# A change to a kernel

A Trainium2 kernel in raw Bass. Each change is traced through the code before it is run; then its result is given, and at the end why.

## The inputs

From the reference program:

~~~python
kernel_name = 'mk_prb_d1_jaxref_r2_8f7a01'
_drawn_inputs = setup_inputs
def setup_inputs(seed: int=0):
    np.random.seed(seed)
    _w = jnp.asarray
    def _L0_attn_setup():
        import jax, jax.numpy as jnp
        import numpy as np
        import math
        N_HEADS = 16
        DIM = 512
        B, S = (2, 1024)
        def _split_heads(x, n_heads):
            b, s, d = x.shape
            dh = d // n_heads
            return x.reshape(b, s, n_heads, dh).transpose(0, 2, 1, 3)
        key = jax.random.key(seed)
        ks = jax.random.split(key, 9)
        std = 0.02
        inp = {'query': jax.random.normal(ks[0], (B, S, DIM), dtype=jnp.float32), 'mask': jnp.ones((B, S), dtype=jnp.int64), 'q_w': jax.random.normal(ks[1], (DIM, DIM), dtype=jnp.float32) * std, 'q_b': jnp.zeros((DIM,), dtype=jnp.float32), 'k_w': jax.random.normal(ks[2], (DIM, DIM), dtype=jnp.float32) * std, 'k_b': jnp.zeros((DIM,), dtype=jnp.float32), 'v_w': jax.random.normal(ks[3], (DIM, DIM), dtype=jnp.float32) * std, 'v_b': jnp.zeros((DIM,), dtype=jnp.float32), 'out_w': jax.random.normal(ks[4], (DIM, DIM), dtype=jnp.float32) * std, 'out_b': jnp.zeros((DIM,), dtype=jnp.float32)}
        return inp
    _L0_attn_in = _L0_attn_setup()
    def _L0_ffn_setup():
        import jax, jax.numpy as jnp
        import numpy as np
        D_MODEL = 512
        key = jax.random.key(seed)
        k_x, k_w, k_a1, k_a2 = jax.random.split(key, 4)
        x = jax.random.normal(k_x, (4, 1024, D_MODEL), dtype=jnp.float32)
        weight = jax.random.normal(k_w, (D_MODEL, D_MODEL), dtype=jnp.float32) * 0.02
        aux_weight1 = jax.random.normal(k_a1, (D_MODEL, D_MODEL), dtype=jnp.float32) * 0.02
        aux_weight2 = jax.random.normal(k_a2, (D_MODEL, D_MODEL), dtype=jnp.float32) * 0.02
        bias = jnp.zeros((D_MODEL,), dtype=jnp.float32)
        return {'x': x, 'weight': weight, 'aux_weight1': aux_weight1, 'aux_weight2': aux_weight2, 'bias': bias}
    _L0_ffn_in = _L0_ffn_setup()
    _d = {'L0_attn_query': _L0_attn_in['query'], 'L0_attn_mask': _L0_attn_in['mask'], 'L0_attn_q_w': _L0_attn_in['q_w'], 'L0_attn_q_b': _L0_attn_in['q_b'], 'L0_attn_k_w': _L0_attn_in['k_w'], 'L0_attn_k_b': _L0_attn_in['k_b'], 'L0_attn_v_w': _L0_attn_in['v_w'], 'L0_attn_v_b': _L0_attn_in['v_b'], 'L0_attn_out_w': _L0_attn_in['out_w'], 'L0_attn_out_b': _L0_attn_in['out_b'], 'L0_ffn_weight': _L0_ffn_in['weight'], 'L0_ffn_aux_weight1': _L0_ffn_in['aux_weight1'], 'L0_ffn_aux_weight2': _L0_ffn_in['aux_weight2'], 'L0_ffn_bias': _L0_ffn_in['bias']}
    _x0 = _d['L0_attn_query']
    _d['L0_attn_query'] = jax.random.normal(jax.random.fold_in(jax.random.key(seed), 1), (4, 2048, 512), dtype=_x0.dtype)
    del _x0
    return _d
def setup_inputs(seed=0):
    import zlib
    import numpy as np
    out = dict(_drawn_inputs(seed))
    spreads = {'L0_attn_q_b': (0.0, 0.8),
     'L0_attn_k_b': (0.0, 2.0),
     'L0_attn_v_b': (0.0, 0.315),
     'L0_attn_out_b': (0.0, 0.1),
     'L0_ffn_bias': (0.0, 0.1)}
    factors = {'L0_attn_q_w': 8.0, 'L0_attn_k_w': 8.0, 'L0_attn_v_w': 8.0}
    for name, (base, spread) in spreads.items():
        noise = np.random.default_rng([zlib.crc32(name.encode()), seed]).standard_normal(out[name].shape)
        drawn = base * np.exp(spread * noise) if base else spread * noise
        out[name] = jnp.asarray(drawn.astype(out[name].dtype))
    for name, factor in factors.items():
        out[name] = (out[name] * factor).astype(out[name].dtype)
    return out
~~~

## The kernel

This version passes the check below. Parts that the changes do not touch are left out, as marked.

~~~python
from contextlib import ExitStack
import concourse.bass as bass
from concourse import mybir
F32 = mybir.dt.float32
F32R = mybir.dt.float32r
ACT = mybir.ActivationFunctionType
ALU = mybir.AluOpType
AX = mybir.AxisListType
P = 128
BATCH, SEQ, DIM = 4, 2048, 512
HEADS = 16
DH = DIM // HEADS
CT = DIM // P
BLK = 512
JT = BLK // P
BLOCKS = BATCH * SEQ // BLK
TB = SEQ // BLK
EPS = 1e-5
SCALE = float(DH) ** -0.5
DMA = 16
PRIME = 16
KT = SEQ // P
QT = SEQ // P
QB = SEQ // BLK
ALL_HEADS = BATCH * HEADS
GROUP = 4
# ... lines 27 to 58 stand in the diff
        sem = lambda name: own.enter_context(nc.semaphore(name))
        raw = {n: sb(f"raw_{n}", [P, CT, DIM]) for n in ("a1", "w", "a2", "q", "k", "v", "o")}
        a1_t, w_t, m1 = sb("a1_t", [P, CT, DIM]), sb("w_t", [P, CT, DIM]), sb("m1", [P, CT, DIM])
        o_hi, o_lo = sb("o_hi", [P, CT, DIM], F32R), sb("o_lo", [P, CT, DIM], F32R)
        bank = own.enter_context(nc.psum_tensor("w_bank", [P, 8, BLK], F32))
        loaded = {n: sem(f"loaded_{n}") for n in raw}
        ident_ready, bank_ready, high_ready, bank_free = sem("ident_ready"), sem("bank_ready"), sem("high_ready"), sem("bank_free")
        small_loaded, wo_stored = sem("small_loaded"), sem("wo_stored")
# ... lines 67 to 72 left out
        high = lambda n: o_hi if n == "o" else keep["w_hi"][:, split.get(n, 3)]
        low = lambda n: o_lo if n == "o" else keep["w_lo"][:, split.get(n, 3)]
# ... lines 75 to 86 left out
        def _(pool):
            nc.gpsimd.memset(keep["ident"][:], 0.0).then_inc(ident_ready, 1)
# ... lines 89 to 94 left out
        def _(act):
# ... lines 96 to 101 left out
            for i in splits:
                act.wait_ge(bank_ready, i + 1)
                _, n, c = banks[i]
                nc.scalar.activation(high(n)[:, c], bank[:, i % 8], ACT.Copy).then_inc(high_ready, 1)
            act.wait_ge(small_loaded, 5 * DMA)
        @block.vector
        def _(dve):
            for i, (_, n, c) in enumerate(banks):
# ... lines 110 to 112 left out
                else:
                    dve.wait_ge(high_ready, splits.index(i) + 1)
# ... lines 115 to 117 left out
        def _(pe):
            pe.wait_ge(ident_ready, 2)
            for i, (kind, n, c) in enumerate(banks):
                if i >= 8:
                    pe.wait_ge(bank_free, i - 7)
                if kind == "turn":
                    if c == 0:
                        pe.wait_ge(loaded[n], DMA)
                    for r in range(CT):
                        last = nc.tensor.transpose(bank[:, i % 8, r * P:(r + 1) * P], raw[n][:, r, c * P:(c + 1) * P],
                                                   keep["ident"][:])
                else:
                    left, right = (a1_t, raw["a2"]) if kind == "m1" else (w_t, m1)
                    if c == 0:
                        pe.wait_ge(bank_free, first_m1 if kind == "m1" else first_m1 + CT)
                        if kind == "m1":
                            pe.wait_ge(loaded["a2"], DMA)
                    for r in range(CT):
                        last = nc.tensor.matmul(bank[:, i % 8], left[:, r, c * P:(c + 1) * P], right[:, r],
                                                start=(r == 0), stop=(r == CT - 1))
                last.then_inc(bank_ready, 1)
def three_passes(nc, out, left_hi, left_lo, right_hi, right_lo):
    for c in range(CT):
        for n, (a, b) in enumerate(((left_hi, right_hi), (left_hi, right_lo), (left_lo, right_hi))):
            last = nc.tensor.matmul(out, a(c), b(c), start=(c == 0 and n == 0), stop=(c == CT - 1 and n == 2))
# ... lines 143 to 150 left out
def build_project(nc, x, dram, keep, first):
    with ExitStack() as own:
        sb = lambda name, shape, dt=F32: own.enter_context(nc.sbuf_tensor(name, shape, dt))
        sem = lambda name: own.enter_context(nc.semaphore(name))
# ... lines 155 to 160 left out
        turned = own.enter_context(nc.psum_tensor("turned", [P, CT, BLK], F32))
        RING = 4
        proj = own.enter_context(nc.psum_tensor("proj", [P, RING, BLK], F32))
        x_loaded = [sem("x_loaded0"), sem("x_loaded1")]
        stats_ready, mean_ready, var_ready, rstd_ready = sem("stats_ready"), sem("mean_ready"), sem("var_ready"), sem("rstd_ready")
        xn_ready, turned_ready, xt_hi_ready, xt_lo_ready = sem("xn_ready"), sem("turned_ready"), sem("xt_hi_ready"), sem("xt_lo_ready")
        proj_ready, hi_ready, proj_free = sem("proj_ready"), sem("hi_ready"), sem("proj_free")
        tanh_ready, half_y, y_ready = sem("tanh_ready"), sem("half_y"), sem("y_ready")
        qk_stored = [sem("q_stored"), sem("k_stored")]
        v_stored, y_stored = sem("v_stored"), sem("y_stored")
        UNITS = 2 * CT + 2 * JT
# ... lines 172 to 179 left out
        def _(sp):
# ... lines 181 to 189 left out
            def body(n, par, ahead):
                for t, names in enumerate((("q_hi", "q_lo"), ("k_hi", "k_lo"))):
                    sp.wait_ge(proj_free, PRIME + n * UNITS + CT * (t + 1))
                    sp.dma_start(channels(dram[names[0]], n), qk_hi[:, t].bitcast(F32)).then_inc(qk_stored[t], DMA)
                    sp.dma_start(channels(dram[names[1]], n), qk_lo[:, t].bitcast(F32)).then_inc(qk_stored[t], DMA)
                sp.wait_ge(proj_free, PRIME + n * UNITS + 2 * CT + JT)
                sp.dma_start(tokens(dram["v"], n), v_out[:]).then_inc(v_stored, DMA)
                sp.wait_ge(y_ready, n * JT + JT)
                sp.dma_start(tokens(dram["y"], n), y_out[:]).then_inc(y_stored, DMA)
                if ahead:
                    sp.dma_start(x_in[:, par], tokens(x, n + 2)).then_inc(x_loaded[par], DMA)
# ... lines 201 to 214 left out
        def _(pool):
# ... lines 216 to 218 left out
            def body(n, par, ahead):
                if ahead:
                    deviation(n + 1, 1 - par)
                for j in range(JT):
                    pool.wait_ge(tanh_ready, n * JT + j + 1)
                    nc.gpsimd.tensor_tensor(y_out[:, j], y_out[:, j], x_in[:, par, j], ALU.add).then_inc(half_y, 1)
                    pool.wait_ge(half_y, n * JT + j + 1)
                    nc.gpsimd.tensor_tensor(y_out[:, j], y_out[:, j], keep["row_bias"][:, 2], ALU.add).then_inc(y_ready, 1)
# ... lines 227 to 229 left out
        def _(act):
            act.sem_inc(hi_ready, PRIME)
            def turn_high(n, par):
                for c in range(CT):
                    act.wait_ge(turned_ready, n * CT + c + 1)
                    nc.scalar.activation(xt_hi[:, par, c], turned[:, c], ACT.Copy).then_inc(xt_hi_ready, 1)
            def body(n, par, ahead):
                for t in range(2):
                    act.wait_ge(qk_stored[t], PRIME + n * (2 * DMA))
                    for g in range(CT):
                        u = t * CT + g
                        act.wait_ge(proj_ready, n * UNITS + u + 1)
                        nc.scalar.activation(qk_hi[:, t, g], proj[:, u % RING], ACT.Identity,
                                             bias=keep["qk_bias"][:, t, g:g + 1]).then_inc(hi_ready, 1)
                if ahead:
                    turn_high(n + 1, 1 - par)
                for j in range(JT):
                    act.wait_ge(proj_free, PRIME + n * UNITS + 2 * CT + JT + j + 1)
                    nc.scalar.activation(y_out[:, j], y_out[:, j], ACT.Tanh).then_inc(tanh_ready, 1)
# ... lines 249 to 251 left out
        def _(dve):
            dve.sem_inc(proj_free, PRIME)
            dve.sem_inc(xn_ready, PRIME)
            def moments(n, par):
                dve.wait_ge(x_loaded[par], PRIME + DMA * (n // 2 + 1))
                for j in range(JT):
                    last = nc.vector.bn_stats(stats[:, j], x_in[:, par, j])
                last.then_inc(stats_ready, 1)
            def aggregate(n):
                for j in range(JT):
                    last = nc.vector.bn_aggr(mean_var[:, j], stats[:, j])
                last.then_inc(mean_ready, 1)
                dve.wait_ge(mean_ready, n + 1)
                nc.vector.tensor_scalar(rstd[:], mean_var[:, :, 1], EPS, None, ALU.add).then_inc(var_ready, 1)
            def normalize(n, par):
                dve.wait_ge(rstd_ready, n + 1)
                for j in range(JT):
                    last = nc.vector.tensor_scalar(xn[:, j], x_in[:, par, j], mean_var[:, j, 0:1], rstd[:, j:j + 1],
                                                   ALU.subtract, ALU.mult)
                last.then_inc(xn_ready, 1)
# ... lines 272 to 276 left out
            def body(n, par, ahead):
                for u in range(2 * CT):
                    t, g = divmod(u, CT)
                    if u == CT and ahead:
                        moments(n + 1, 1 - par)
                        dve.wait_ge(stats_ready, n + 2)
                    dve.wait_ge(hi_ready, PRIME + n * (2 * CT) + u + 1)
                    nc.vector.scalar_tensor_tensor(qk_lo[:, t, g], proj[:, u % RING], keep["qk_bias"][:, t, g:g + 1],
                                                   qk_hi[:, t, g].bitcast(F32), ALU.add,
                                                   ALU.subtract).then_inc(proj_free, 1)
                    if u == CT and ahead:
                        aggregate(n + 1)
                    if u == CT + 1 and ahead:
                        normalize(n + 1, 1 - par)
                if ahead:
                    turn_low(n + 1, 1 - par)
                for j in range(JT):
                    if j == 0:
                        dve.wait_ge(v_stored, PRIME + n * DMA)
                    u = 2 * CT + j
                    dve.wait_ge(proj_ready, n * UNITS + u + 1)
                    nc.vector.tensor_tensor(v_out[:, j], proj[:, u % RING], keep["row_bias"][:, 0],
                                            ALU.add).then_inc(proj_free, 1)
                for j in range(JT):
                    if j == 0:
                        dve.wait_ge(y_stored, PRIME + n * DMA)
                    u = 2 * CT + JT + j
                    dve.wait_ge(proj_ready, n * UNITS + u + 1)
                    nc.vector.tensor_tensor(y_out[:, j], proj[:, u % RING], keep["row_bias"][:, 1],
                                            ALU.add).then_inc(proj_free, 1)
# ... lines 307 to 313 left out
        def _(pe):
            w_hi, w_lo = keep["w_hi"], keep["w_lo"]
            def turn(n, par):
                pe.wait_ge(xn_ready, PRIME + n + 1)
                for c in range(CT):
                    for j in range(JT):
                        last = nc.tensor.transpose(turned[:, c, j * P:(j + 1) * P], xn[:, j, c * P:(c + 1) * P],
                                                   keep["ident"][:])
                    last.then_inc(turned_ready, 1)
            def body(n, par, ahead):
                pe.wait_ge(xt_lo_ready, n * CT + CT)
                x_hi = lambda c: xt_hi[:, par, c]
                x_lo = lambda c: xt_lo[:, par, c]
                for u in range(2 * CT):
                    t, g = divmod(u, CT)
                    pe.wait_ge(proj_free, PRIME + n * UNITS + u - RING + 1)
                    three_passes(nc, proj[:, u % RING], lambda c: w_hi[:, t, c, g * P:(g + 1) * P],
                                 lambda c: w_lo[:, t, c, g * P:(g + 1) * P], x_hi, x_lo).then_inc(proj_ready, 1)
                if ahead:
                    turn(n + 1, 1 - par)
                for u in range(2 * CT, UNITS):
                    t, j = divmod(u - 2 * CT, JT)
                    pe.wait_ge(proj_free, PRIME + n * UNITS + u - RING + 1)
                    three_passes(nc, proj[:, u % RING], lambda c: x_hi(c)[:, j * P:(j + 1) * P],
                                 lambda c: x_lo(c)[:, j * P:(j + 1) * P], lambda c: w_hi[:, 2 + t, c],
                                 lambda c: w_lo[:, 2 + t, c]).then_inc(proj_ready, 1)
            turn(0, 0)
            pairs(pe, body, True)
def build_attend(nc, dram, out, first):
    with ExitStack() as own:
        sb = lambda name, shape, dt=F32: own.enter_context(nc.sbuf_tensor(name, shape, dt))
        ps = lambda name, shape: own.enter_context(nc.psum_tensor(name, shape, F32))
        sem = lambda name: own.enter_context(nc.semaphore(name))
        q_st = [first["q_stack"]] + [sb(f"q_stack{r}", [P, SEQ], F32R) for r in range(1, GROUP)]
        k_st = [first["k_stack"]] + [sb(f"k_stack{r}", [P, SEQ], F32R) for r in range(1, GROUP)]
# ... lines 349 to 355 stand in the diff
        pv_copy = [sb(f"pv_copy{s}", [P, BLK]) for s in range(2)]
# ... lines 357 to 364 stand in the diff
        head_loaded = [first["loaded"]] + [sem(f"head_loaded{r}") for r in range(1, GROUP)]
        row_loaded = [sem(f"row_loaded{r}") for r in range(GROUP)]
        scores_ready, probs_ready, tile_used = sem("scores_ready"), sem("probs_ready"), sem("tile_used")
# ... lines 368 to 374 stand in the diff
        tiled = lambda t: t[:].rearrange("p (c t) -> p c t", c=CT)
# ... lines 376 to 382 stand in the diff
        ctx_loaded, y_loaded = [sem("ctx_loaded0"), sem("ctx_loaded1")], [sem("y_loaded0"), sem("y_loaded1")]
        hi_ready, lo_ready, bank_ready, res_ready = sem("ctx_hi_ready"), sem("ctx_lo_ready"), sem("out_bank_ready"), sem("res_ready")
        stored = [sem("stored0"), sem("stored1")]
        HEAD_DMAS = 7
        CTX_DMAS = QB
        def heads(eng, body):
            with eng.Fori(0, ALL_HEADS // GROUP - 1) as i:
                after = eng.snap(i + 1)
                for r in range(GROUP):
                    body(i * GROUP + r, r, GROUP, after * GROUP + (r + 1 - GROUP))
            for r in range(GROUP):
                body(ALL_HEADS - GROUP + r, r, GROUP - 1 - r, ALL_HEADS - GROUP + r + 1)
        def block_pairs(eng, body):
            with eng.Fori(1, BLOCKS // 2 - 1) as i:
                for par in range(2):
                    body(i * 2 + par, par, True)
# ... lines 399 to 402 left out
        def _(sp):
            for s in (*head_loaded, *row_loaded, *context_stored, *stored):
                sp.sem_inc(s, PRIME)
            def load(h, r):
                load_head(sp, dram, h, q_st[r], k_st[r], v_sb[r], head_loaded[r])
            def load_row(h, r):
                sp.wait_ge(max_row_ready, h + 1)
                sp.dma_start(q_st[r][MROW:MROW + 1, :].bitcast(F32), max_row[:].bitcast(F32)).then_inc(row_loaded[r], DMA)
            def spread_ratios(h, r):
                sp.wait_ge(sums_copied, PRIME + h + 1)
                sp.dma_start(dram["sums"][r % 2:r % 2 + 1, :].rearrange("o (q t) -> (o q) t", q=QB),
                             sum_copy[r % 2][0:P:DH, :]).then_inc(sums_stored, DMA)
                sp.wait_ge(sums_stored, h * DMA + DMA)
                sp.dma_start(sums_col[:], dram["sums"][r % 2:r % 2 + 1, :].rearrange("o (p c) -> (o p) c", p=P)
                             ).then_inc(sums_loaded, DMA)
                sp.wait_ge(recip_ready, h + 1)
                sp.dma_start(dram["ratio"][r % 2:r % 2 + 1, :].rearrange("o (p c) -> (o p) c", p=P),
                             ratio_col[:]).then_inc(ratio_stored, DMA)
                sp.wait_ge(ratio_stored, h * DMA + DMA)
                for q in range(QB):
                    row = dram["ratio"][r % 2:r % 2 + 1, q * BLK:(q + 1) * BLK]
                    sp.dma_start(ratio[q * DH:(q + 1) * DH, :], row.broadcast_to([DH, BLK])).then_inc(ratio_loaded, DMA)
            def store(h, r):
                sp.wait_ge(context_ready, PRIME + h + 1)
                for q in range(QB):
                    sp.dma_start(dram["ctx"][bass.ds(h * DH, DH), q * BLK:(q + 1) * BLK],
                                 ctx_out[r % 2][q * DH:(q + 1) * DH, :]).then_inc(context_stored[r % 2], DMA)
            def load_context(n, par):
                src = dram["ctx"][bass.ds((n // TB) * DIM, DIM), bass.ds((n % TB) * BLK, BLK)]
                sp.dma_start(ctx_in[par], src.rearrange("(c p) t -> p c t", p=P)).then_inc(ctx_loaded[par], DMA)
            tokens = lambda t, n: t[bass.ds(n * BLK, BLK), :].rearrange("(j p) c -> p j c", p=P)
            def load_y(n, par):
                sp.dma_start(y_in[par], tokens(dram["y"], n)).then_inc(y_loaded[par], DMA)
            def store_result(n, par):
                sp.wait_ge(res_ready, PRIME + n * JT + JT)
                sp.dma_start(tokens(out, n), res[par]).then_inc(stored[par], DMA)
# ... lines 439 to 448 stand in the diff
                        load_context(n + 2, n)
                    load_y(1, 1)
                    store_result(0, 0)
                    load_y(2, 0)
                spread_ratios(h, r)
                store(h, r)
                if not isinstance(h, int):
                    load(h + GROUP, r)
                elif more == 2:
                    sp.dma_start(wo_hi[:].bitcast(F32), dram["wo_hi"].rearrange("(r p) c -> p r c", p=P)).then_inc(w_loaded, DMA)
                    sp.dma_start(wo_lo[:].bitcast(F32), dram["wo_lo"].rearrange("(r p) c -> p r c", p=P)).then_inc(w_loaded, DMA)
                    for n in range(2):
                        load_context(n, n)
                elif more == 1:
                    load_y(0, 0)
            heads(sp, body)
            store_result(1, 1)
            load_y(3, 1)
            for s in context_stored:
                sp.wait_ge(s, PRIME + CTX_DMAS * DMA * ALL_HEADS // 2)
# ... lines 469 to 473 left out
                if ahead:
                    load_y(n + 2, par)
            block_pairs(sp, output)
            for s in stored:
                sp.wait_ge(s, PRIME + DMA * BLOCKS // 2)
# ... lines 479 to 484 stand in the diff
            nc.gpsimd.affine_select(out=ident[:], in_=ident[:], compare_op=ALU.not_equal, fill=1.0, base=0,
                                    pattern=[[-1, P]], channel_multiplier=1).then_inc(consts_ready, 1)
# ... lines 487 to 504 stand in the diff
            for s in (probs_ready, pv_copied, sums_copied):
                act.sem_inc(s, PRIME)
            def exps(h, kt):
                for q in range(QB):
                    if q == 0:
                        act.wait_ge(tile_used, PRIME + h * KT + kt - PROBS + 1)
# ... lines 511 to 526 stand in the diff
                nc.scalar.activation(ctx_hi[par], ctx_in[par], ACT.Copy).then_inc(hi_ready, 1)
            for kt in range(CUT):
                exps(0, kt)
# ... lines 530 to 547 stand in the diff
            block_pairs(act, lambda n, par, ahead: high(n + 2, par) if ahead else None)
# ... lines 549 to 619 stand in the diff
                                        ALU.subtract).then_inc(lo_ready, 1)
            def results(n, par):
                dve.wait_ge(y_loaded[par], (n // 2) * DMA + DMA)
                dve.wait_ge(stored[par], PRIME + (n // 2) * DMA)
                for j in range(JT):
# ... lines 625 to 630 stand in the diff
                    low(n + 1, 1 - par)
                results(n, par)
            block_pairs(dve, output)
        @block.tensor
        def _(pe):
            pe.sem_inc(tile_used, PRIME)
            pe.sem_inc(sums_ready, PRIME)
            def max_scores(s, r, k):
# ... lines 639 to 654 stand in the diff
                for q in range(QB):
                    last = nc.tensor.matmul(bank[q * DH:(q + 1) * DH, :], left, right[:, q * BLK:(q + 1) * BLK],
                                            start=start, stop=stop)
                return last
# ... lines 659 to 725 stand in the diff
                    pe.wait_ge(res_ready, PRIME + n * JT + j - JT + 1)
                    three_passes(nc, out_banks[j], lambda c: ctx_hi[par][:, c, j * P:(j + 1) * P],
                                 lambda c: ctx_lo[par][:, c, j * P:(j + 1) * P], lambda c: wo_hi[:, c],
                                 lambda c: wo_lo[:, c]).then_inc(bank_ready, 1)
            heads(pe, body)
# ... lines 731 to 738 stand in the diff
    x, out = x.flatten_outer_dims(), out.flatten_outer_dims()
    scratch = lambda name, shape: nc.dram_tensor(name, shape, F32, kind="Internal").ap()
    dram = {n: scratch(f"s_{n}", [BATCH * DIM, SEQ]) for n in ("q_hi", "q_lo", "k_hi", "k_lo", "ctx")}
    dram |= {n: scratch(f"s_{n}", [BATCH * SEQ, DIM]) for n in ("v", "y")}
    dram |= {n: scratch(f"s_{n}", [DIM, DIM]) for n in ("wo_hi", "wo_lo")}
    dram |= {n: scratch(f"s_{n}", [2, SEQ]) for n in ("sums", "ratio")}
    with ExitStack() as outer, ExitStack() as ctx:
        sb = lambda name, shape, dt=F32: outer.enter_context(nc.sbuf_tensor(name, shape, dt))
        first = {
            "q_stack": sb("q_stack0", [P, SEQ], F32R), "k_stack": sb("k_stack0", [P, SEQ], F32R),
            "v_head": sb("v_head0", [P, KT, DH]), "loaded": outer.enter_context(nc.semaphore("head_loaded0")),
        }
        sb = lambda name, shape, dt=F32: ctx.enter_context(nc.sbuf_tensor(name, shape, dt))
        keep = {
            "ident": sb("ident", [P, P]), "ones": sb("ones", [P, DH]), "power": sb("power", [P, JT]),
# ... lines 754 to 780 left out
~~~

## The check

Each version is built for the chip and then run in the instruction-level simulator with its race detector on. The run must end, and the outputs must be finite and agree with the reference within bounds. A version can fail by a data race, a semaphore race, a deadlock, NaN or inf, wrong values, a read of memory that it has not written, or a refusal by the build. The simulator fills memory that was never written with NaN and refuses most reads of bytes that still belong to an earlier tile.

## Change 1, to the kernel above

~~~diff
--- before.py
+++ after.py
@@ -27,32 +27,36 @@
 ROWS = 3 * DH
 MROW = ROWS
 PROBS = 8
-ST_BANKS = 3
-SM_BANKS = 3
+BANKS = 3
 UNITS = KT * QB
-TURN_ROUND = 44
 PER_TILE = UNITS // KT
-AHEAD = 3
-TURN_UNIT = PER_TILE
-POOL_TILES = list(range(11))
-DVE_TILES = [11, 12, 13]
-POOL_SUM_KT, DVE_SUM_KT = 2, 5
-CUT = 6
+AHEAD = 4
+TURN_SLOT = 8
+RECIP_UNIT = 48
+CUT = 4
+DIRECT = [2, 5, 8, 11, 14]
+POOL_TILES = [kt for kt in range(KT) if kt not in DIRECT]
 POOL_ADDS = len(POOL_TILES) - 1
-DVE_CHUNKS = QB * (len(DVE_TILES) - 1)
+SCALE_ADD = 6
 PACK = SEQ // P
-SUM_WORK = {8: 0, 10: 1, 12: 2, 14: 3, 20: 4, 22: 5, 25: 6, 29: 7}
-RECIP_UNIT, SCALE_UNIT = 16, 34
-def place(u):
-    return u % 3 if u < TURN_ROUND else (UNITS - 2 - u) % 3
-def read_before(u):
-    return next(v for v in range(u - 1, u - UNITS, -1) if place(v % UNITS) == place(u)) + 1
-assert UNITS == 64 and ST_BANKS == SM_BANKS == 3
-assert min(u + 1 - read_before(u) for u in range(UNITS)) == 2
+def sm_slot(k):
+    return k if k < TURN_SLOT else k + 1
+def sm_place(slot):
+    return slot % BANKS
+def sm_units_before(k):
+    if sm_slot(k) < BANKS:
+        return (-1, 0, 0)[k]
+    old = sm_slot(k) - BANKS
+    return old + 1 if old < TURN_SLOT else old
+def st_slot(u):
+    return u + (u >= 22) + (u >= 44)
+def st_place(u):
+    return st_slot(u) % BANKS
+def st_units_before(u):
+    return next(v for v in range(u - 1, u - UNITS, -1) if st_place(v % UNITS) == st_place(u)) + 1
+assert UNITS == 64 and sm_slot(UNITS - 1) == 64 and st_slot(UNITS - 1) == 65
 def adds_after(kt):
     return max(1, POOL_TILES.index(kt))
-def chunks_after(kt):
-    return QB * max(1, DVE_TILES.index(kt))
 def build_weights(nc, ctx, w, dram, keep):
     with ExitStack() as own:
         sb = lambda name, shape, dt=F32: own.enter_context(nc.sbuf_tensor(name, shape, dt))
@@ -349,7 +353,6 @@
         v_sb = [first["v_head"]] + [sb(f"v_head{r}", [P, KT, DH]) for r in range(1, GROUP)]
         probs = [sb(f"probs{s}", [P, SEQ]) for s in range(PROBS)]
         pool_sum = [sb(f"pool_sum{s}", [P, SEQ]) for s in range(2)]
-        dve_sum = sb("dve_sum", [P, SEQ])
         ones, ident = sb("ones_att", [P, DH]), sb("ident_att", [P, P])
         part_max, row_max = sb("part_max", [P, UNITS]), sb("row_max", [P, QT])
         max_row = sb("max_row", [QT, P], F32R)
@@ -357,8 +360,8 @@
         sum_copy = [sb(f"sum_copy{s}", [P, BLK]) for s in range(2)]
         sums_col, ratio_col, ratio = sb("sums_col", [P, PACK]), sb("ratio_col", [P, PACK]), sb("ratio", [P, BLK])
         ctx_out = [sb(f"ctx_out{s}", [P, BLK]) for s in range(2)]
-        st_bank = ps("st_bank", [P, ST_BANKS, BLK])
-        sm_bank = ps("sm_bank", [P, SM_BANKS, BLK])
+        st_bank = ps("st_bank", [P, BANKS, BLK])
+        sm_bank = ps("sm_bank", [P, BANKS, BLK])
         pv_bank = ps("pv_bank", [P, BLK])
         sum_bank = ps("sum_bank", [P, BLK])
         consts_ready, ident_zero = sem("consts_ready"), sem("ident_zero")
@@ -368,7 +371,7 @@
         max_scores_ready, max_scores_read = sem("max_scores_ready"), sem("max_scores_read")
         row_max_ready, turned_ready, max_row_ready = sem("row_max_ready"), sem("max_turned"), sem("max_row_ready")
         pool_added, sums_ready, recip_ready, context_ready = sem("pool_added"), sem("sums_ready"), sem("recip_ready"), sem("context_ready")
-        pv_copied, sums_copied, dve_added = sem("pv_copied"), sem("sums_copied"), sem("dve_added")
+        pv_copied, sums_copied = sem("pv_copied"), sem("sums_copied")
         sums_stored, sums_loaded, ratio_stored, ratio_loaded = sem("sums_stored"), sem("sums_loaded"), sem("ratio_stored"), sem("ratio_loaded")
         context_stored = [sem("context_stored0"), sem("context_stored1")]
         wo_hi, wo_lo = sb("wo_hi_sb", [P, CT, DIM], F32R), sb("wo_lo_sb", [P, CT, DIM], F32R)
@@ -376,7 +379,7 @@
         ctx_in = [tiled(q_st[0]).bitcast(F32), tiled(k_st[0]).bitcast(F32)]
         y_in = [tiled(pool_sum[0]), tiled(q_st[3]).bitcast(F32)]
         ctx_hi, ctx_lo = [tiled(q_st[2]), tiled(q_st[1])], [tiled(k_st[2]), tiled(k_st[1])]
-        res = [tiled(probs[DVE_TILES[0] % PROBS]), tiled(probs[DVE_TILES[1] % PROBS])]
+        res = [tiled(probs[DIRECT[2] % PROBS]), tiled(probs[DIRECT[3] % PROBS])]
         out_banks = [sm_bank[:, 0], sm_bank[:, 1], sm_bank[:, 2], st_bank[:, 0]]
         assert len(out_banks) == JT and BLK == DIM
         w_loaded = sem("wo_loaded")
@@ -439,10 +442,9 @@
             for h in range(1, GROUP):
                 load(h, h)
             load_row(0, 0)
-            load_row(1, 1)
             def body(h, r, more, following):
-                if more >= 2:
-                    load_row(following + 1, (r + 2) % GROUP)
+                if more >= 1:
+                    load_row(following, (r + 1) % GROUP)
                 if more == 0:
                     for n in range(2):
                         sp.wait_ge(lo_ready, n + 1)
@@ -479,6 +481,7 @@
         @block.gpsimd
         def _(pool):
             pool.sem_inc(pool_added, PRIME)
+            pool.sem_inc(context_ready, PRIME)
             nc.gpsimd.memset(ident[:], 0.0).then_inc(ident_zero, 1)
             nc.gpsimd.memset(ones[:], 1.0).then_inc(consts_ready, 1)
             pool.wait_ge(ident_zero, 1)
@@ -487,18 +490,28 @@
             for r in range(GROUP):
                 pool.wait_ge(consts_ready, 2 + r)
                 nc.gpsimd.memset(k_st[r][MROW:MROW + 1, :].bitcast(F32), 1.0).then_inc(consts_ready, 1)
+            def add(h, r, i):
+                total, kt = pool_sum[r % 2], POOL_TILES[i + 1]
+                if i == 0:
+                    pool.wait_ge(sums_ready, PRIME + h - 1)
+                pool.wait_ge(probs_ready, PRIME + h * UNITS + QB * (kt + 1))
+                one = probs[POOL_TILES[0] % PROBS] if i == 0 else total
+                if i:
+                    pool.wait_ge(pool_added, PRIME + h * POOL_ADDS + i)
+                nc.gpsimd.tensor_tensor(total[:], one[:], probs[kt % PROBS][:], ALU.add).then_inc(pool_added, 1)
+            def scale(h, r):
+                pool.wait_ge(pv_copied, PRIME + h + 1)
+                pool.wait_ge(ratio_loaded, h * (QB * DMA) + QB * DMA)
+                pool.wait_ge(context_stored[r % 2], PRIME + (h // 2) * (CTX_DMAS * DMA))
+                nc.gpsimd.tensor_tensor(ctx_out[r % 2][:], pv_copy[r % 2][:], ratio[:], ALU.mult).then_inc(context_ready, 1)
+            for i in range(POOL_ADDS):
+                add(0, 0, i)
             def body(h, r, more, following):
-                total = pool_sum[r % 2]
-                for i, kt in enumerate(POOL_TILES[1:]):
-                    if i == 0:
-                        pool.wait_ge(sums_ready, PRIME + h - 1)
-                    pool.wait_ge(probs_ready, PRIME + h * (KT * QB) + QB * (kt + 1))
-                    if i == 0:
-                        one = probs[POOL_TILES[0] % PROBS]
-                    else:
-                        pool.wait_ge(pool_added, PRIME + h * POOL_ADDS + i)
-                        one = total
-                    nc.gpsimd.tensor_tensor(total[:], one[:], probs[kt % PROBS][:], ALU.add).then_inc(pool_added, 1)
+                for i in range(POOL_ADDS):
+                    if i == SCALE_ADD:
+                        scale(h, r)
+                    if more >= 1:
+                        add(following, (r + 1) % GROUP, i)
             heads(pool, body)
         @block.scalar
         def _(act):
@@ -511,16 +524,18 @@
                         old, back = ((kt - PROBS), 0) if kt >= PROBS else (kt - PROBS + KT, 1)
                         if old in POOL_TILES:
                             act.wait_ge(pool_added, PRIME + h * POOL_ADDS - back * POOL_ADDS + adds_after(old))
-                        if old in DVE_TILES:
-                            act.wait_ge(dve_added, PRIME + h * DVE_CHUNKS - back * DVE_CHUNKS + chunks_after(old))
-                    act.wait_ge(scores_ready, h * (KT * QB) + kt * QB + q + 1)
+                    act.wait_ge(scores_ready, h * UNITS + kt * QB + q + 1)
                     nc.scalar.activation(probs[kt % PROBS][:, q * BLK:(q + 1) * BLK],
-                                         st_bank[:, place(kt * QB + q)], ACT.Exp,
+                                         st_bank[:, st_place(kt * QB + q)], ACT.Exp,
                                          scale=SCALE).then_inc(probs_ready, 1)
             def copy_bank(h, r, bank, copies, ready, value, copied):
                 act.wait_ge(ready, value)
                 act.wait_ge(context_ready, PRIME + h - 1)
                 nc.scalar.activation(copies[r % 2][:], bank[:], ACT.Copy).then_inc(copied, 1)
+            def copy_pv(h, r):
+                copy_bank(h, r, pv_bank, pv_copy, tile_used, PRIME + h * KT + KT, pv_copied)
+            def copy_sums(h, r):
+                copy_bank(h, r, sum_bank, sum_copy, sums_ready, PRIME + h + 1, sums_copied)
             def high(n, par):
                 act.wait_ge(ctx_loaded[par], (n // 2) * DMA + DMA)
                 act.wait_ge(res_ready, PRIME + n * JT - JT)
@@ -530,18 +545,19 @@
             def body(h, r, more, following):
                 for kt in range(CUT, KT):
                     exps(h, kt)
-                if more == 0:
+                if more:
+                    for kt in range(CUT):
+                        exps(following, kt)
+                        if kt == 1:
+                            copy_pv(h, r)
+                        if kt == 3:
+                            copy_sums(h, r)
+                else:
                     act.wait_ge(context_ready, PRIME + h)
                     high(0, 0)
-                for kt in range(CUT):
-                    if more:
-                        exps(h + 1, kt)
-                    if kt == 0:
-                        copy_bank(h, r, pv_bank, pv_copy, tile_used, PRIME + h * KT + KT, pv_copied)
-                        if more == 0:
-                            high(1, 1)
-                    if kt == DVE_SUM_KT:
-                        copy_bank(h, r, sum_bank, sum_copy, sums_ready, PRIME + h + 1, sums_copied)
+                    copy_pv(h, r)
+                    high(1, 1)
+                    copy_sums(h, r)
             heads(act, body)
             for n in range(2, 4):
                 high(n, n % 2)
@@ -549,71 +565,33 @@
         @block.vector
         def _(dve):
             dve.sem_inc(max_scores_read, PRIME)
-            dve.sem_inc(context_ready, PRIME)
             dve.sem_inc(res_ready, PRIME)
             dve.sem_inc(row_max_ready, PRIME)
             def negate(s):
                 dve.wait_ge(turned_ready, s + 1)
-                nc.vector.tensor_scalar(max_row[:], sum_bank[0:QT, 0:P], -1.0, None,
+                nc.vector.tensor_scalar(max_row[:], sm_bank[0:QT, sm_place(TURN_SLOT), 0:P], -1.0, None,
                                         ALU.mult).then_inc(max_row_ready, 1)
-            def work(kind, n, h, r):
-                if kind == "add":
-                    i, q = divmod(n, QB)
-                    cols = slice(q * BLK, (q + 1) * BLK)
-                    kt = DVE_TILES[i + 1]
-                    if n == 0:
-                        dve.wait_ge(sums_ready, PRIME + h)
-                    if q == 0:
-                        dve.wait_ge(probs_ready, PRIME + h * UNITS + QB * (kt + 1))
-                    if i and q == 0:
-                        dve.wait_ge(dve_added, PRIME + h * DVE_CHUNKS + i * QB)
-                    one = probs[DVE_TILES[0] % PROBS] if i == 0 else dve_sum
-                    nc.vector.tensor_tensor(dve_sum[:, cols], one[:, cols], probs[kt % PROBS][:, cols],
-                                            ALU.add).then_inc(dve_added, 1)
-                elif kind == "recip":
-                    dve.wait_ge(sums_loaded, h * DMA + DMA)
-                    nc.vector.reciprocal(ratio_col[:], sums_col[:]).then_inc(recip_ready, 1)
-                else:
-                    dve.wait_ge(ratio_loaded, h * (QB * DMA) + QB * DMA)
-                    dve.wait_ge(context_stored[r % 2], PRIME + (h // 2) * (CTX_DMAS * DMA))
-                    nc.vector.tensor_tensor(ctx_out[r % 2][:], pv_copy[r % 2][:], ratio[:],
-                                            ALU.mult).then_inc(context_ready, 1)
-            def maxima(s, r, units=True, old=True, mid=True, new=True):
+            def recip(h):
+                dve.wait_ge(sums_loaded, h * DMA + DMA)
+                nc.vector.reciprocal(ratio_col[:], sums_col[:]).then_inc(recip_ready, 1)
+            def maxima(s, units=True, old=True, new=True):
                 for k in range(UNITS):
-                    if k == TURN_UNIT and new:
+                    if k == TURN_SLOT and new:
                         negate(s - 1)
                     if units:
                         if k == 0:
                             dve.wait_ge(row_max_ready, PRIME + s)
                         dve.wait_ge(max_scores_ready, s * UNITS + k + 1)
-                        nc.vector.tensor_reduce(part_max[:, k:k + 1], sm_bank[:, place(k)], AX.X,
+                        nc.vector.tensor_reduce(part_max[:, k:k + 1], sm_bank[:, sm_place(sm_slot(k))], AX.X,
                                                 ALU.max).then_inc(max_scores_read, 1)
-                    if mid and k in SUM_WORK:
-                        work("add", SUM_WORK[k], s - 2, (r - 2) % GROUP)
-                    if old and k == RECIP_UNIT:
-                        work("recip", 0, s - 3, (r - 3) % GROUP)
-                    if old and k == SCALE_UNIT:
-                        work("scale", 0, s - 3, (r - 3) % GROUP)
+                    if k == RECIP_UNIT and old:
+                        recip(s - 2)
                 if units:
                     dve.wait_ge(max_scores_read, PRIME + s * UNITS + UNITS)
                     nc.vector.tensor_reduce(row_max[:], part_max[:].rearrange("p (q b) -> p q b", b=QB), AX.X,
                                             ALU.max).then_inc(row_max_ready, 1)
-            dve.sem_inc(dve_added, PRIME)
-            maxima(0, 0, old=False, mid=False, new=False)
-            maxima(1, 1, old=False, mid=False)
-            maxima(2, 2, old=False)
-            def body(h, r, more, following):
-                if more == 0:
-                    low(0, 0)
-                    low(1, 1)
-                    dve.wait_ge(tile_used, PRIME + h * KT + KT)
-                    results(0, 0)
-                    work("recip", 0, h, r)
-                    low(2, 0)
-                    results(1, 1)
-                    work("scale", 0, h, r)
-                else:
-                    maxima(following + 2, (r + 3) % GROUP, units=more >= 3, mid=more >= 1, new=more >= 2)
+            maxima(0, old=False, new=False)
+            maxima(1, old=False)
             def low(n, par):
                 dve.wait_ge(hi_ready, n + 1)
                 nc.vector.tensor_tensor(ctx_lo[par], ctx_in[par], ctx_hi[par].bitcast(F32),
@@ -625,6 +603,17 @@
                     dve.wait_ge(bank_ready, n * JT + j + 1)
                     nc.vector.tensor_tensor(res[par][:, j], out_banks[j], y_in[par][:, j],
                                             ALU.add).then_inc(res_ready, 1)
+            def body(h, r, more, following):
+                if more == 0:
+                    low(0, 0)
+                    low(1, 1)
+                    dve.wait_ge(tile_used, PRIME + h * KT + KT)
+                    results(0, 0)
+                    recip(h)
+                    low(2, 0)
+                    results(1, 1)
+                else:
+                    maxima(following + 1, units=more >= 2)
             heads(dve, body)
             def output(n, par, ahead):
                 if ahead or par == 0:
@@ -639,16 +628,23 @@
                 q, b = divmod(k, QB)
                 if k == 0:
                     pe.wait_ge(head_loaded[r], PRIME + (s // GROUP) * (HEAD_DMAS * DMA) + HEAD_DMAS * DMA)
-                pe.wait_ge(max_scores_read, PRIME + s * UNITS + read_before(k))
-                nc.tensor.matmul(sm_bank[:, place(k)], q_st[r][0:ROWS, q * P:(q + 1) * P],
+                pe.wait_ge(max_scores_read, PRIME + s * UNITS + sm_units_before(k))
+                if k == TURN_SLOT + BANKS - 1:
+                    pe.wait_ge(max_row_ready, s)
+                nc.tensor.matmul(sm_bank[:, sm_place(sm_slot(k))], q_st[r][0:ROWS, q * P:(q + 1) * P],
                                  k_st[r][0:ROWS, b * BLK:(b + 1) * BLK], start=True,
                                  stop=True).then_inc(max_scores_ready, 1)
+            def turn_max(s, s_next=True):
+                pe.wait_ge(row_max_ready, PRIME + s + 1)
+                if s_next:
+                    pe.wait_ge(max_scores_read, PRIME + s * UNITS + UNITS + TURN_SLOT - BANKS + 1)
+                nc.tensor.transpose(sm_bank[0:QT, sm_place(TURN_SLOT), 0:P], row_max[:], ident[:]).then_inc(turned_ready, 1)
             def scores(h, r, kt, q):
                 u = kt * QB + q
                 if u == 0:
                     pe.wait_ge(row_loaded[r], PRIME + (h // GROUP) * DMA + DMA)
-                pe.wait_ge(probs_ready, PRIME + h * UNITS + read_before(u))
-                nc.tensor.matmul(st_bank[:, place(u)], k_st[r][0:ROWS + 1, kt * P:(kt + 1) * P],
+                pe.wait_ge(probs_ready, PRIME + h * UNITS + st_units_before(u))
+                nc.tensor.matmul(st_bank[:, st_place(u)], k_st[r][0:ROWS + 1, kt * P:(kt + 1) * P],
                                  q_st[r][0:ROWS + 1, q * BLK:(q + 1) * BLK], start=True,
                                  stop=True).then_inc(scores_ready, 1)
             def spread(bank, left, right, start, stop):
@@ -659,67 +655,63 @@
             def use(h, r, kt):
                 if kt == 0:
                     pe.wait_ge(pv_copied, PRIME + h)
-                pe.wait_ge(probs_ready, PRIME + h * (KT * QB) + QB * (kt + 1))
+                pe.wait_ge(probs_ready, PRIME + h * UNITS + QB * (kt + 1))
                 tile = probs[kt % PROBS]
                 last = spread(pv_bank, v_sb[r][:, kt], tile, kt == 0, kt == KT - 1)
-                if kt in direct:
-                    if kt == direct[0]:
-                        final = isinstance(h, int) and h == ALL_HEADS - 1
-                        pe.wait_ge(max_row_ready, h + 1 if final else h + 2)
-                        if final:
-                            pe.wait_ge(sums_copied, PRIME + h)
-                    last = spread(sum_bank, ones[:], tile, kt == direct[0], False)
+                if kt in DIRECT:
+                    if kt == DIRECT[0]:
+                        pe.wait_ge(sums_copied, PRIME + h)
+                    last = spread(sum_bank, ones[:], tile, kt == DIRECT[0], False)
                 last.then_inc(tile_used, 1)
-            def add_partial(h, r, kt):
-                if kt == POOL_SUM_KT:
-                    pe.wait_ge(pool_added, PRIME + h * POOL_ADDS + POOL_ADDS)
-                    spread(sum_bank, ones[:], pool_sum[r % 2], False, False)
-                if kt == DVE_SUM_KT:
-                    pe.wait_ge(dve_added, PRIME + h * DVE_CHUNKS + DVE_CHUNKS)
-                    spread(sum_bank, ones[:], dve_sum, False, True).then_inc(sums_ready, 1)
-            direct = [kt for kt in range(KT) if kt not in POOL_TILES + DVE_TILES]
-            def turn_max(s):
-                pe.wait_ge(row_max_ready, PRIME + s + 1)
-                pe.wait_ge(sums_copied, PRIME + s - 1)
-                nc.tensor.transpose(sum_bank[0:QT, 0:P], row_max[:], ident[:]).then_inc(turned_ready, 1)
-            def step(h, r, kt, following, more, last):
+            def add_partial(h, r):
+                pe.wait_ge(pool_added, PRIME + h * POOL_ADDS + POOL_ADDS)
+                spread(sum_bank, ones[:], pool_sum[r % 2], False, True).then_inc(sums_ready, 1)
+            def both_scores(h, r, kt, following, more):
                 if kt < KT - AHEAD:
                     s, ahead, k0 = following, 1, PER_TILE * (kt + AHEAD)
                 else:
                     s, ahead, k0 = following + 1, 2, PER_TILE * (kt - KT + AHEAD)
+                if k0 == TURN_SLOT and more >= 1:
+                    turn_max(following, more >= 2)
                 for q in range(QB):
                     if more >= ahead:
                         max_scores(s, (r + ahead) % GROUP, k0 + q)
-                    elif q == ST_BANKS and last:
-                        use(*last)
-                        last = None
                     scores(h, r, kt, q)
-                if last:
-                    use(*last)
-                if kt == KT - AHEAD and more >= 1:
-                    turn_max(following)
             for k in range(UNITS):
                 max_scores(0, 0, k)
             pe.wait_ge(consts_ready, 2 + GROUP)
-            for k in range(TURN_UNIT):
+            for k in range(AHEAD * PER_TILE):
+                if k == TURN_SLOT:
+                    turn_max(0)
                 max_scores(1, 1, k)
-            turn_max(0)
-            for k in range(TURN_UNIT, AHEAD * PER_TILE):
-                max_scores(1, 1, k)
-            for kt in range(CUT):
-                step(0, 0, kt, 1, 2, (0, 0, kt - 1) if kt else None)
+            for p in range(CUT // 2):
+                both_scores(0, 0, 2 * p, 1, 2)
+                both_scores(0, 0, 2 * p + 1, 1, 2)
+                if p:
+                    use(0, 0, 2 * p - 2)
+                    use(0, 0, 2 * p - 1)
             def body(h, r, more, following):
                 r1 = (r + 1) % GROUP
-                for kt in range(CUT, KT):
-                    step(h, r, kt, following, more, (h, r, kt - 1))
-                for kt in range(CUT):
-                    last = (following, r1, kt - 1) if kt else (h, r, KT - 1)
-                    if more >= 1:
-                        step(following, r1, kt, following + 1, more - 1, last)
-                    elif kt == 0:
-                        use(*last)
-                    if more >= 1:
-                        add_partial(h, r, kt)
+                for p in range(CUT // 2, KT // 2):
+                    both_scores(h, r, 2 * p, following, more)
+                    both_scores(h, r, 2 * p + 1, following, more)
+                    use(h, r, 2 * p - 2)
+                    use(h, r, 2 * p - 1)
+                if more >= 1:
+                    for p in range(CUT // 2):
+                        both_scores(following, r1, 2 * p, following + 1, more - 1)
+                        both_scores(following, r1, 2 * p + 1, following + 1, more - 1)
+                        if p == 0:
+                            use(h, r, KT - 2)
+                            use(h, r, KT - 1)
+                        else:
+                            use(following, r1, 2 * p - 2)
+                            use(following, r1, 2 * p - 1)
+                        if p == 1:
+                            add_partial(h, r)
+                else:
+                    use(h, r, KT - 2)
+                    use(h, r, KT - 1)
             def output(n, par, ahead):
                 pe.wait_ge(lo_ready, n + 1)
                 for j in range(JT):
@@ -731,8 +723,7 @@
             pe.wait_ge(w_loaded, 2 * DMA)
             pe.wait_ge(max_row_ready, ALL_HEADS)
             output(0, 0, True)
-            for kt in (POOL_SUM_KT, DVE_SUM_KT):
-                add_partial(ALL_HEADS - 1, (ALL_HEADS - 1) % GROUP, kt)
+            add_partial(ALL_HEADS - 1, (ALL_HEADS - 1) % GROUP)
             output(1, 1, True)
             block_pairs(pe, output)
 def build_program(nc, x, w, out):
~~~

### Trace

1. Hunks in order.
- Constants: `BANKS`, `AHEAD = 4`, `TURN_SLOT = 8`, `CUT = 4`, `DIRECT = [2,5,8,11,14]`, eleven Pool tiles, new slot maps for `st_bank` and `sm_bank`.
- Buffers: `dve_sum` and `dve_added` go; `res` moves to probs slots 8%8=0 and 11%8=3.
- SP: row loads run one head ahead instead of two.
- Pool: primes `context_ready`, adds for `following`, takes over `scale`.
- ACT: `copy_pv` after tile 1, `copy_sums` after tile 3.
- DVE: `negate` reads `sm_bank` place 2; `recip` at k=48; maxima run two heads ahead of the body.
- PE: turn moves to `sm_bank`; scores go in pairs of tiles; one partial sum per head.

2. Do the `sm_bank` waits match the occupants? k=0..7 take slots 0..7, k=8..63 take slots 9..64. k=0 (bank 0) follows slot 63, k=62 of the last head; the wait is s*64-1, which is k=62 read. k=1 (bank 1) follows slot 64, k=63, with wait s*64. k=2 (bank 2) follows slot 62, k=61; 0 covers it. k=8: slot 9 follows slot 6, count 7. k=9 follows slot 7, count 8. k=11: slot 12 follows slot 9, k=8, count 9. k=63: slot 64 follows slot 61, k=60, count 61. All exact.

3. Turn slot 8 is bank 2. Its earlier occupant is k=5 of head s+1, and `UNITS + TURN_SLOT - BANKS + 1` gives (s+1)*64+6, so k=5 is read. The next occupant is slot 11, k=10, where `pe.wait_ge(max_row_ready, s)` waits for `negate(s-1)`. k=8 and k=9 use banks 0 and 1, so the reader in bank 2 meets no PE write. For s=0 the wait is for 0 and k=5 is covered by count 8.

4. When is the turn issued? `k0 == TURN_SLOT` gives kt=14, where `turn_max(following)` precedes `max_scores(following + 1)` k=8; DVE's `maxima(h+2)` calls `negate(h+1)` at its k=8. The prologue does turn 0 before k=8 of head 1. With more=1 (h=62) there is no next head; `row_max_ready` then implies every maximum of head 63 was read. Turns 0..63 each occur once.

5. Can `negate(h+1)` overwrite `max_row` while the row DMA of head h reads it? Turn h+1 sits at kt=14 of head h, behind `pe.wait_ge(row_loaded[r], ...)` at u=0 of that head. `turned_ready` carries that order to DVE. `row_max` is rewritten only after DVE passed the preceding negate, hence after the transpose read it.

6. `st_bank`: slots jump at u=22 and u=44. u=21 is slot 21 (bank 0), u=22 slot 23 (bank 2), whose previous user is u=20, count 21. u=24 is slot 25 (bank 1), previous u=19, count 20. u=44 is slot 46 (bank 1), previous u=42 in slot 43, count 43. u=63 is slot 65 (bank 2). u=0 follows u=61, count -2. Writer and ACT reader both use `st_place`, so the search over actual places protects them.

7. Pool adds: tiles 0,1 | 3 | 4 | 6 | 7 | 9 | 10 | 12 | 13 | 15, ten adds. `exps(h,8)` overwrites tile 0 and needs 1 add; old=9 needs 6; old=15 needs 10. For h=0, kt=1 the value is 16-10+6=12, already primed. Direct tiles are protected by the `tile_used` wait. `pool_sum[r%2]` is reused after `sums_ready` PRIME+h-1, which is head h-2. Chained in-place adds wait on `pool_added`.

8. Sum accumulation: start at tile 2, then 5, 8, 11, 14, then `pool_sum` with stop. The next head's tile 2 waits `sums_copied` PRIME+h. `add_partial(h)` comes after tiles 0 and 1 of the next head, neither of which touches `sum_bank`. Every tile is counted once: 5 direct plus 11 pooled. The Trainium skill's PSUM page says a starting matmul clears the bank across the quadrants it writes; the four output bands start at 0, 32, 64, 96, so they are independent.

9. Could PE and ACT block each other? PE issues scores for tiles 0,1 of h+1, then uses 14,15 of h; ACT does exps 0,1 and then `copy_pv`, satisfied by those uses. PE issues scores 2,3, then use 0, which waits for that copy. ACT does exps 2,3, then `copy_sums`, satisfied by `add_partial` after uses 0,1. PE's use 2 follows scores 4,5 and needs the sum copy, which waits for nothing later on PE. `exps(h+1,2)` needs seven adds of head h, the seventh behind `scale(h-1)`.

10. Follow that: `scale(h-1)` needs `recip(h-1)`, in `maxima(h+1)` at k=48, issued by PE at kt=8 of head h. The recip needs sums stored by SP after `load_row(h)`, whose turn was at kt=14 of head h-1, and `copy_sums(h-1)` at tile 3 of head h. All precede. The scale needs only adds 0..5 of head h on Pool, tiles up to 9. `exps(h,8..15)` need at most five adds of the current head. No cycle.

11. SP `store(h)` then `load(h+4)` into `q_st[r]`, `k_st[r]`, `v_sb[r]`: `context_ready` follows `pv_copied`, which follows all sixteen uses of h. First consumer is kt=12 of head h+2, guarded by `head_loaded`. `load_row(h+1)` overwrites the row of head h-3 after turn h+1, long after those scores.

12. Scale buffers: `pv_copy[r%2]` and `sum_copy[r%2]` are rewritten after `context_ready` PRIME+h-1, that is scale(h-2). `ratio` is refilled after SP's store waited for the previous scale. `ratio_col` is rewritten after `sums_loaded`, issued past the `ratio_stored` wait. `ctx_out` waits 64 per same-parity head. Operands are all SBUF, legal for GpSimd, which the skill's GPSIMD page bars only from PSUM. `context_ready` is incremented by Pool alone.

13. Tail, h=62: `maxima(64, units=False)` does negate 63 and recip 62. `load_y(0,0)` fills `pool_sum[0]` after head 62's sums were copied; head 63 uses `pool_sum[1]`. h=63: high(0) writes `q_st[2]` after context 62; high(1) follows `copy_pv(63)`, so `load_y(1,1)` into `q_st[3]` comes after the last scores. `results(0,0)` writes probs slot 0, last tile 8, direct, after `tile_used`; slot 3 holds tile 11, direct as well, so no Pool reader remains.

14. Tail progress: PE output(0) waits for 64 negates, then `add_partial(63)`; ACT `copy_sums`, SP spread, DVE recip, ACT high(2), DVE low(2), results(1), Pool scale(63), SP store. DVE no longer multiplies, so results(1) needs only output(1) and `y_in[1]`, both earlier. No loop. `low` and `results` are defined before `heads(dve, body)` runs.

15. Weighing: no fault followed from any step. The riskiest new access is the transpose into `sm_bank` place 2 among live maxima, closed before by the +6 wait and after by `pe.wait_ge(max_row_ready, s)` at k=10. Next is the moved `res`, closed by tiles 8 and 11 being direct. Some neighbouring lines are left out, which leaves a small doubt. The forecast is a pass.

Verdict before the run: it passes the check (chance of passing: 90 in 100).

### Result

The version passed the check. It also gave the right result on a Trainium2 chip.

## Why change 1 passed

A near version failed with a data race:

~~~text
PsumBankConflict: PSUM bank conflict (core 0): PE WRITE(sm_bank) and the earlier DVE READ(sm_bank) both use PSUM bank 5, partitions 0-31, and nothing orders them: the earlier instruction is DVE instruction #631 and engine PE is only synchronized with DVE instructions through #630.
Prior Instruction I-5612 : DVE TensorReduce wait:S[max_scores_ready]>=70 out=[dt.float32@part_max_set+5:[[64, 128], [1, 1]]] in=[dt.float32@sm_bank_set+1024:[[1536, 128], [1, 512]]] op=AluOpType.max axis=AxisListType.X  update:S[max_scores_read]++1
[cut]
~~~

From that version to this one:

~~~diff
--- before.py
+++ after.py
@@ -46,5 +46,5 @@
 def sm_units_before(k):
     if sm_slot(k) < BANKS:
-        return (0, 0, -1)[k]
+        return (-1, 0, 0)[k]
     old = sm_slot(k) - BANKS
     return old + 1 if old < TURN_SLOT else old
@@ -380,5 +380,5 @@
         y_in = [tiled(pool_sum[0]), tiled(q_st[3]).bitcast(F32)]
         ctx_hi, ctx_lo = [tiled(q_st[2]), tiled(q_st[1])], [tiled(k_st[2]), tiled(k_st[1])]
-        res = [tiled(probs[DIRECT[0] % PROBS]), tiled(probs[DIRECT[1] % PROBS])]
+        res = [tiled(probs[DIRECT[2] % PROBS]), tiled(probs[DIRECT[3] % PROBS])]
         out_banks = [sm_bank[:, 0], sm_bank[:, 1], sm_bank[:, 2], st_bank[:, 0]]
         assert len(out_banks) == JT and BLK == DIM
@@ -635,6 +635,8 @@
                                  k_st[r][0:ROWS, b * BLK:(b + 1) * BLK], start=True,
                                  stop=True).then_inc(max_scores_ready, 1)
-            def turn_max(s):
+            def turn_max(s, s_next=True):
                 pe.wait_ge(row_max_ready, PRIME + s + 1)
+                if s_next:
+                    pe.wait_ge(max_scores_read, PRIME + s * UNITS + UNITS + TURN_SLOT - BANKS + 1)
                 nc.tensor.transpose(sm_bank[0:QT, sm_place(TURN_SLOT), 0:P], row_max[:], ident[:]).then_inc(turned_ready, 1)
             def scores(h, r, kt, q):
@@ -671,5 +673,5 @@
                     s, ahead, k0 = following + 1, 2, PER_TILE * (kt - KT + AHEAD)
                 if k0 == TURN_SLOT and more >= 1:
-                    turn_max(following)
+                    turn_max(following, more >= 2)
                 for q in range(QB):
                     if more >= ahead:
~~~

The easiest place to break is the transpose that `turn_max` writes into `sm_bank`. `sm_place(TURN_SLOT)` is 8 % 3 = 2, and the previous occupant of place 2 is unit k=5 of head s+1. The PE has just issued k=7 of that head, whose own wait, `sm_units_before(7)`, is 5. That proves only the reads of k=0 to 4.

The added line `pe.wait_ge(max_scores_read, PRIME + s * UNITS + UNITS + TURN_SLOT - BANKS + 1)` asks for (s+1)*64+6 reads, so k=5 is read first.

The near version lacked this wait. Its message names a DVE read with `S[max_scores_ready]>=70`, which is s=1, k=5, output at `part_max` +5, input at `sm_bank` +1024, which is place 2. The PE was synchronized only through #630, the instruction before #631. The PE instruction is not printed, but it is likely the transpose of `turn_max(0)`.

The rule, from the message and the PSUM page, is that a PE write and a DVE read of one bank and quadrant must be ordered. The far side is closed by `pe.wait_ge(max_row_ready, s)` before k=10 reuses place 2. With no next head, `turn_max(following, more >= 2)` drops the extra wait, and `row_max_ready` already covers all reads of the last head.

The trace in hindsight. The forecast was right. Step 3 decided it, by naming k=5 as the earlier occupant and the count of (s+1)*64+6; step 15 ranked this access as the riskiest, and the near run confirms that.

Step 14 is false in "results(1) needs only output(1) and y_in[1]": `results` also has `dve.wait_ge(stored[par], PRIME + (n // 2) * DMA)`, which for n=1 asks for 16. SP's priming meets it, so the absence of a cycle stands.

The counts in steps 2, 6, 7 and 10 recount correctly, but "All exact" in step 2 is too strong: k=2 follows k=61, so s*64-2 reads would do, and the code waits for s*64, which is safe but not exact. The pass settles the doubt over left-out lines for the simulator, and the separate chip run gave the right result.

To carry over. When a transpose is slipped into a ring of PSUM banks shared with other matmuls, work out which unit last used that bank and check that the PE's waits cover that unit's read, then that the next user of the bank waits for the transpose's reader.
